# A change to a kernel

A Trainium2 kernel in raw Bass. Each change is traced through the code before it is run; then its result is given, and at the end why.

## The inputs

From the reference program:

~~~python
kernel_name = 'mk_adj_seq_d1_adj_r2_b36a2c'
~~~

The reference program's inputs, by name, type and shape:

~~~text
x: float32 [64, 128, 256]
adj: bool [64, 128, 128]
L0_gnn_ln1_g: float32 [256]
L0_gnn_ln1_b: float32 [256]
L0_gnn_ln2_g: float32 [256]
L0_gnn_ln2_b: float32 [256]
L0_gnn_Wq: float32 [256, 256]
L0_gnn_bq: float32 [256]
L0_gnn_Wk: float32 [256, 256]
L0_gnn_bk: float32 [256]
L0_gnn_Wv: float32 [256, 256]
L0_gnn_bv: float32 [256]
L0_gnn_Wo: float32 [256, 256]
L0_gnn_bo: float32 [256]
L0_gnn_W1: float32 [256, 1024]
L0_gnn_b1: float32 [1024]
L0_gnn_W2: float32 [1024, 256]
L0_gnn_b2: float32 [256]
~~~

## The kernel

This version passes the check below.

~~~python
from contextlib import ExitStack
import concourse.bass as bass
from concourse import mybir
F32 = mybir.dt.float32
F32R = mybir.dt.float32r
I32 = mybir.dt.int32
U8 = mybir.dt.uint8
ALU = mybir.AluOpType
ACT = mybir.ActivationFunctionType
P = 128
G = 4
HEADS = 8
EPS = 1e-5
MASKED = 1e30
RSQRT_GUESS = 1597463007.0
NEWTON = 3
RS_PARTS = 1 + NEWTON
RS_STEPS = 5 + 3 * NEWTON
BANK_COLS = 512
TA, TB, WA, WB = 4, 5, 6, 7
XT = 2
UP_BANKS = (WA, WB, TA, TB)
def wait(eng, sem, value):
    if isinstance(value, int) and value <= 0:
        return
    eng.wait_ge(sem, value)
def hold_for(eng, sem, value, passed):
    if isinstance(value, int):
        return wait(eng, sem, value)
    eng.wait_ge(sem, value)
    eng.sem_inc(passed, 1)
def graph_layer(nc, x, adj, ln1_g, ln1_b, ln2_g, ln2_b, Wq, bq, Wk, bk, Wv, bv, Wo, bo, W1, b1, W2, b2, out):
    B, S, H = x.shape
    FF = W1.shape[1]
    NG = B // G
    D = H // HEADS
    KC = H // P
    FC = FF // P
    R = P // D
    TOK = G * P
    SCALE = float(D) ** -0.5
    assert S == P and D == 32 and TOK == BANK_COLS and KC == 2
    with ExitStack() as ctx:
        def sb(name, shape, dt=F32):
            return ctx.enter_context(nc.sbuf_tensor(name, shape, dt))
        def sem(name):
            return ctx.enter_context(nc.semaphore(name))
        ps = ctx.enter_context(nc.psum_tensor("ps", [P, 8, BANK_COLS], F32))
        w_hi = sb("w_hi", [P, 4, KC, H], F32R)
        w_lo = sb("w_lo", [P, 4, KC, H], F32R)
        w1_hi = sb("w1_hi", [P, KC, FF], F32R)
        w1_lo = sb("w1_lo", [P, KC, FF], F32R)
        w2_hi = sb("w2_hi", [P, FC, H], F32R)
        w2_lo = sb("w2_lo", [P, FC, H], F32R)
        stage_a = sb("stage_a", [P, 4, KC, H])
        stage_b = sb("stage_b", [P, KC, FF])
        stage_c = sb("stage_c", [P, FC, H])
        g1c, b1c, g2c, b2c = (sb(n, [P, KC]) for n in ("g1c", "b1c", "g2c", "b2c"))
        bqkv = sb("bqkv", [P, 3, KC])
        bff = sb("bff", [P, FC])
        qkv_bias = sb("qkv_bias", [P, 3, KC])
        ff_bias = sb("ff_bias", [P, FC])
        v_bias_wide = sb("v_bias_wide", [P, KC, P])
        bo_row = sb("bo_row", [P, H])
        b2_row = sb("b2_row", [P, H])
        o_bias_row = sb("o_bias_row", [P, H])
        ident = sb("ident", [P, P])
        x_in = sb("x_in", [P, G, H])
        adj_in = sb("adj_in", [P, G, S], U8)
        mask = sb("mask", [P, G, S])
        x_res = sb("x_res", [P, G, H])
        x_hat = sb("x_hat", [P, G, H])
        xT_hi = sb("xT_hi", [P, KC, TOK], F32R)
        xT_lo = sb("xT_lo", [P, KC, TOK], F32R)
        qT = sb("qT", [P, KC, TOK])
        kT = sb("kT", [P, KC, TOK])
        v_sb = sb("v_sb", [P, G, H])
        masked = sb("masked", [P, 2, HEADS, S])
        row_max = sb("row_max", [P, 2, HEADS])
        neg_max = sb("neg_max", [P, 2, HEADS])
        prob = sb("prob", [P, 2, HEADS, S])
        row_sum = sb("row_sum", [P, 2, HEADS])
        inv_sum = sb("inv_sum", [P, 2, HEADS])
        prob_n = sb("prob_n", [P, 2, HEADS, S])
        pT = sb("pT", [P, HEADS, S])
        oT_hi = sb("oT_hi", [P, KC, P], F32R)
        oT_lo = sb("oT_lo", [P, KC, P], F32R)
        x2 = sb("x2", [P, G, H])
        x2_res = sb("x2_res", [P, G, H])
        x2_hat = sb("x2_hat", [P, G, H])
        x2T_hi = sb("x2T_hi", [P, KC, TOK], F32R)
        x2T_lo = sb("x2T_lo", [P, KC, TOK], F32R)
        h_f32 = sb("h_f32", [P, 2, TOK])
        h_hi = sb("h_hi", [P, FC, TOK], F32R)
        h_lo = sb("h_lo", [P, FC, TOK], F32R)
        y_out = sb("y_out", [P, G, H])
        st = [sb(f"st{n}", [P, G, 6]) for n in (1, 2)]
        mv = [sb(f"mv{n}", [P, G, 2]) for n in (1, 2)]
        neg_mu = [sb(f"neg_mu{n}", [P, G]) for n in (1, 2)]
        rstd = [sb(f"rstd{n}", [P, G]) for n in (1, 2)]
        rs_tmp = [[sb(f"rs_{t}{n}", [P, G]) for t in ("var_eps", "neg_half", "a")] for n in (1, 2)]
        half_bits = sb("half_bits", [P, G], I32)
        wa_in, wb_in, wc_in, vec_in = (sem(n) for n in ("wa_in", "wb_in", "wc_in", "vec_in"))
        x_loaded, adj_loaded, y_stored = (sem(n) for n in ("x_loaded", "adj_loaded", "y_stored"))
        ident_ready, bias_mm, bias_ready, wide_ready, orow_mm, orow_ready, w_ready, fold = (
            sem(n) for n in ("ident_ready", "bias_mm", "bias_ready", "wide_ready", "orow_mm", "orow_ready",
                             "w_ready", "fold"))
        pe_xT, pe_qk, pe_v, pe_score, pe_pT, pe_pv, pe_wo, pe_x2T, pe_w1, pe_w2 = (
            sem(n) for n in ("pe_xT", "pe_qk", "pe_v", "pe_score", "pe_pT", "pe_pv", "pe_wo", "pe_x2T",
                             "pe_w1", "pe_w2"))
        xT_hi_ok, qk_ok, exp_ok, x2T_hi_ok, h_f32_ok, h_hi_ok, pT_a_ok, oT_hi_ok = (
            sem(n) for n in ("xT_hi_ok", "qk_ok", "exp_ok", "x2T_hi_ok", "h_f32_ok", "h_hi_ok", "pT_a_ok",
                             "oT_hi_ok"))
        xT_lo_ok, v_ok, max_ok, neg_max_ok, inv_ok, x2T_lo_ok, h_lo_ok, pT_b_ok, oT_lo_ok, x2_ok, y_ok = (
            sem(n) for n in ("xT_lo_ok", "v_ok", "max_ok", "neg_max_ok", "inv_ok", "x2T_lo_ok", "h_lo_ok",
                             "pT_b_ok", "oT_lo_ok", "x2_ok", "y_ok"))
        stats_ok = [sem(f"stats{n}_ok") for n in (1, 2)]
        mv_ok = [sem(f"mv{n}_ok") for n in (1, 2)]
        rs_step = [sem(f"rs_step{n}") for n in (1, 2)]
        prob_n_ok, x_hat_ok, x_res_ok, x2_res_ok, x2_hat_ok, mask_ok = (
            sem(n) for n in ("prob_n_ok", "x_hat_ok", "x_res_ok", "x2_res_ok", "x2_hat_ok", "mask_ok"))
        pool_passed, dve_passed = sem("pool_passed"), sem("dve_passed")
        block = ctx.enter_context(nc.Block())
        @block.sync
        def _(sp):
            def load_group(i, first_graph):
                wait(sp, x_hat_ok, i * G)
                wait(sp, x_res_ok, i * G)
                wait(sp, mask_ok, i)
                sp.dma_start(x_in[:, :, :], x[bass.ds(first_graph, G)].rearrange("g p d -> p g d")).then_inc(x_loaded, 16)
                sp.dma_start(adj_in[:, :, :], adj[bass.ds(first_graph, G)].rearrange("g p d -> p g d")).then_inc(adj_loaded, 16)
            def store_group(m, first_graph):
                for j in range(G):
                    wait(sp, y_ok, 1 + m * G + (j + 1))
                    sp.dma_start(out[bass.ds(first_graph + j, 1)].rearrange("g p d -> p (g d)"),
                                 y_out[:, j, :]).then_inc(y_stored, 16)
            sp.sem_inc(y_stored, 1)
            sp.sem_inc(y_ok, 1)
            for n, w in enumerate((Wq, Wk, Wv, Wo)):
                sp.dma_start(stage_a[:, n, :, :], w.rearrange("(c p) n -> p c n", p=P)).then_inc(wa_in, 16)
            load_group(0, 0)
            sp.dma_start(stage_b[:, :, :], W1.rearrange("(c p) n -> p c n", p=P)).then_inc(wb_in, 16)
            sp.dma_start(stage_c[:, :, :], W2.rearrange("(c p) n -> p c n", p=P)).then_inc(wc_in, 16)
            load_group(1, G)
            with sp.Fori(1, NG - 1) as i:
                ahead = sp.snap(i * G + G)
                behind = [sp.snap(i * G - G + j) for j in range(G)]
                load_group(i + 1, ahead)
                for j in range(G):
                    sp.wait_ge(y_ok, 1 + i * G - G + (j + 1))
                    sp.dma_start(out[bass.ds(behind[j], 1)].rearrange("g p d -> p (g d)"),
                                 y_out[:, j, :]).then_inc(y_stored, 16)
            store_group(NG - 2, (NG - 2) * G)
            store_group(NG - 1, (NG - 1) * G)
            sp.wait_ge(y_stored, 1 + 16 * B)
        @block.tensor
        def _(pe):
            def split_mm(dst, pairs, before_lo=lambda: None):
                passes = [p for sh, sl, mh, ml in pairs for p in ((sh, mh), (sl, mh))]
                passes += [(sh, ml) for sh, sl, mh, ml in pairs]
                for n, (s, m) in enumerate(passes):
                    if n == 2 * len(pairs):
                        before_lo()
                    last = pe.matmul(dst, s, m, start=(n == 0), stop=(n == len(passes) - 1))
                return last
            def transpose_group(src, bank, done):
                for c in range(KC):
                    for j in range(G):
                        last = pe.transpose(ps[:, bank + c, j * P:(j + 1) * P], src[:, j, c * P:(c + 1) * P], ident[:, :])
                    last.then_inc(done, 1)
            def transpose_x(i):
                wait(pe, x_hat_ok, i * G + G)
                transpose_group(x_hat, XT, pe_xT)
            def q_k(i, products):
                for b in products:
                    n, c = divmod(b, KC)
                    cols = slice(c * P, (c + 1) * P)
                    if b == 0:
                        wait(pe, xT_hi_ok, i * KC + KC)
                        wait(pe, max_ok, i * G * KC)
                    split_mm(ps[:, b, :],
                             [(w_hi[:, n, k, cols], w_lo[:, n, k, cols], xT_hi[:, k, :], xT_lo[:, k, :])
                              for k in range(KC)], lambda: wait(pe, xT_lo_ok, i * KC + KC)).then_inc(pe_qk, 1)
            def values(i, graphs):
                for j in graphs:
                    if j == 0:
                        wait(pe, x2_ok, i * G)
                    if j == 1:
                        wait(pe, y_ok, 1 + i * G - G)
                    rows = slice(j * P, (j + 1) * P)
                    split_mm(ps[:, (WA, WB, TA, TB)[j], 0:H],
                             [(xT_hi[:, k, rows], xT_lo[:, k, rows], w_hi[:, 2, k, :], w_lo[:, 2, k, :])
                              for k in range(KC)]).then_inc(pe_v, 1)
            def scores(i, j):
                if j == 0:
                    wait(pe, qk_ok, i * 4 + 4)
                else:
                    wait(pe, max_ok, i * G * KC + j * KC)
                rows = slice(j * P, (j + 1) * P)
                for c in range(KC):
                    for r in range(R):
                        part = slice(r * D, (r + 1) * D)
                        last = pe.matmul(ps[:, r, c * P:(c + 1) * P], qT[part, c, rows], kT[part, c, rows],
                                         start=True, stop=True)
                last.then_inc(pe_score, 1)
            def transpose_probs(i, j):
                if j == 0:
                    wait(pe, v_ok, i * G + G)
                    wait(pe, h_hi_ok, i * FC)
                else:
                    wait(pe, oT_hi_ok, i * G + j)
                    wait(pe, oT_lo_ok, i * G + j)
                for c in range(KC):
                    wait(pe, prob_n_ok, i * G * KC + (j * KC + c + 1))
                    for r in range(R):
                        last = pe.transpose(ps[:, TA + c, r * P:(r + 1) * P], prob_n[:, j % 2, c * R + r, :], ident[:, :])
                    last.then_inc(pe_pT, 1)
            def attend(i, j):
                wait(pe, pT_a_ok, i * G + (j + 1))
                wait(pe, pT_b_ok, i * G + (j + 1))
                for c in range(KC):
                    for r in range(R):
                        h = c * R + r
                        last = pe.matmul(ps[r * D:(r + 1) * D, TA, c * P:(c + 1) * P], v_sb[:, j, h * D:(h + 1) * D],
                                         pT[:, h, :], start=True, stop=True)
                last.then_inc(pe_pv, 1)
            def project(i, j):
                wait(pe, oT_hi_ok, i * G + (j + 1))
                wait(pe, oT_lo_ok, i * G + (j + 1))
                wait(pe, x2_ok, i * G + j)
                split_mm(ps[:, WA, 0:H], [(oT_hi[:, k, :], oT_lo[:, k, :], w_hi[:, 3, k, :], w_lo[:, 3, k, :])
                                          for k in range(KC)]).then_inc(pe_wo, 1)
            def mlp_transpose(m, v_read):
                wait(pe, v_ok, v_read)
                wait(pe, x2_hat_ok, m * G + G)
                transpose_group(x2_hat, TA, pe_x2T)
            def mlp_up(m):
                wait(pe, x2T_hi_ok, m * KC + KC)
                for f in range(FC):
                    cols = slice(f * P, (f + 1) * P)
                    if f >= 4:
                        wait(pe, h_hi_ok, m * FC + (f - 3))
                    split_mm(ps[:, UP_BANKS[f % 4], :],
                             [(w1_hi[:, k, cols], w1_lo[:, k, cols], x2T_hi[:, k, :], x2T_lo[:, k, :])
                              for k in range(KC)], lambda: wait(pe, x2T_lo_ok, m * KC + KC)).then_inc(pe_w1, 1)
            def mlp_down(m, j, half=None):
                rows = slice(j * P, (j + 1) * P)
                passes = [p for f in range(FC) for p in ((h_hi[:, f, rows], w2_hi[:, f, :]),
                                                         (h_hi[:, f, rows], w2_lo[:, f, :]),
                                                         (h_lo[:, f, rows], w2_hi[:, f, :]))]
                first, end = {None: (0, 3 * FC), 0: (0, 3 * FC // 2), 1: (3 * FC // 2, 3 * FC)}[half]
                if first == 0:
                    wait(pe, h_hi_ok, m * FC + FC)
                    wait(pe, h_lo_ok, m * FC + FC)
                    wait(pe, y_ok, 1 + m * G + j)
                for n in range(first, end):
                    last = pe.matmul(ps[:, WB, 0:H], *passes[n], start=(n == 0), stop=(n == 3 * FC - 1))
                if end == 3 * FC:
                    last.then_inc(pe_w2, 1)
            def body(i, with_mlp, with_next):
                m = i - 1
                q_k(i, (0,))
                if with_mlp:
                    project(m, G - 1)
                q_k(i, (1, 2, 3))
                values(i, (0, 1))
                scores(i, 0)
                values(i, (2, 3))
                if with_mlp:
                    mlp_transpose(m, i * G + G)
                scores(i, 1)
                if with_mlp:
                    mlp_up(m)
                for j in range(G):
                    last = j == G - 1
                    if with_mlp and last:
                        mlp_down(m, j, 0)
                    transpose_probs(i, j)
                    if j >= 1:
                        project(i, j - 1)
                    if with_next and last:
                        transpose_x(i + 1)
                    if with_mlp:
                        mlp_down(m, j, 1 if last else None)
                    attend(i, j)
                    if j + 2 < G:
                        scores(i, j + 2)
            pe.wait_ge(wa_in, 64)
            pe.wait_ge(vec_in, 16 * 10)
            for n in range(3):
                for c in range(KC):
                    for k in range(KC):
                        pe.matmul(ps[:, 0, n * KC + c:n * KC + c + 1], stage_a[:, n, k, c * P:(c + 1) * P],
                                  b1c[:, k:k + 1], start=(k == 0), stop=(k == KC - 1))
            pe.wait_ge(wb_in, 16)
            for f in range(FC):
                for k in range(KC):
                    last = pe.matmul(ps[:, 0, 8 + f:9 + f], stage_b[:, k, f * P:(f + 1) * P], b2c[:, k:k + 1],
                                     start=(k == 0), stop=(k == KC - 1))
            last.then_inc(bias_mm, 1)
            pe.wait_ge(wide_ready, 1)
            for k in range(KC):
                last = pe.matmul(ps[:, 1, 0:H], v_bias_wide[:, k, :], stage_a[:, 3, k, :], start=(k == 0), stop=(k == KC - 1))
            last.then_inc(orow_mm, 1)
            pe.wait_ge(ident_ready, 2)
            pe.wait_ge(orow_ready, 1)
            pe.wait_ge(w_ready, 7)
            transpose_x(0)
            body(0, False, True)
            pe.wait_ge(w_ready, 11)
            with pe.Fori(1, NG - 1) as i:
                body(i, True, True)
            body(NG - 1, True, False)
            project(NG - 1, G - 1)
            mlp_transpose(NG - 1, NG * G)
            pe.wait_ge(x2_ok, NG * G)
            pe.wait_ge(y_ok, 1 + (NG - 1) * G)
            mlp_up(NG - 1)
            for j in range(G):
                mlp_down(NG - 1, j)
        @block.scalar
        def _(act):
            def copy_T(i, hi, bank, mm_done, done):
                for c in range(KC):
                    wait(act, mm_done, i * KC + (c + 1))
                    act.copy(hi[:, c, :], ps[:, bank + c, :]).then_inc(done, 1)
            def q_k(i):
                for n, dst in enumerate((qT, kT)):
                    for c in range(KC):
                        wait(act, pe_qk, i * 4 + (n * KC + c + 1))
                        act.activation(dst[:, c, :], ps[:, n * KC + c, :], ACT.Identity, bias=qkv_bias[:, n, c:c + 1],
                                       scale=(SCALE, 1.0)[n]).then_inc(qk_ok, 1)
            def exps(i, j, chunks=range(KC)):
                for c in chunks:
                    wait(act, neg_max_ok, i * G * KC + (j * KC + c + 1))
                    for h in range(c * R, (c + 1) * R):
                        last = act.activation(prob[:, j % 2, h, :], masked[:, j % 2, h, :], ACT.Exp,
                                              bias=neg_max[:, j % 2, h:h + 1], accum_out=row_sum[:, j % 2, h:h + 1])
                    last.then_inc(exp_ok, 1)
            def probs_T(i, j):
                wait(act, pe_pT, i * G * KC + (j * KC + 1))
                act.copy(pT[:, 0:R, :], ps[:, TA, :].rearrange("p (h q) -> p h q", h=R)).then_inc(pT_a_ok, 1)
            def attn_hi(i, j):
                wait(act, pe_pv, i * G + (j + 1))
                act.copy(oT_hi[:, :, :], ps[:, TA, 0:KC * P].rearrange("p (c q) -> p c q", c=KC)).then_inc(oT_hi_ok, 1)
            def gelus(m):
                for f in range(FC):
                    wait(act, pe_w1, m * FC + (f + 1))
                    if f >= 2:
                        wait(act, h_lo_ok, m * FC + (f - 1))
                    act.activation(h_f32[:, f % 2, :], ps[:, UP_BANKS[f % 4], :], ACT.Gelu,
                                   bias=ff_bias[:, f:f + 1]).then_inc(h_f32_ok, 1)
                    act.activation(h_hi[:, f, :], ps[:, UP_BANKS[f % 4], :], ACT.Gelu,
                                   bias=ff_bias[:, f:f + 1]).then_inc(h_hi_ok, 1)
            def body(i, with_mlp, with_next):
                q_k(i)
                exps(i, 0, (0,))
                if with_mlp:
                    copy_T(i - 1, x2T_hi, TA, pe_x2T, x2T_hi_ok)
                exps(i, 0, (1,))
                if with_mlp:
                    gelus(i - 1)
                for j in range(G):
                    probs_T(i, j)
                    if j + 1 < G:
                        exps(i, j + 1)
                    elif with_next:
                        copy_T(i + 1, xT_hi, XT, pe_xT, xT_hi_ok)
                    attn_hi(i, j)
            for t, src in ((g1c[:, :], ln1_g), (b1c[:, :], ln1_b), (g2c[:, :], ln2_g), (b2c[:, :], ln2_b), (bqkv[:, 0, :], bq),
                           (bqkv[:, 1, :], bk), (bqkv[:, 2, :], bv), (bff[:, :], b1)):
                act.dma_start(t, src.rearrange("(c p) -> p c", p=P), allow_slow_non_contiguous=True).then_inc(vec_in, 16)
            act.dma_start(bo_row[:, :], bo.partition_broadcast(P)).then_inc(vec_in, 16)
            act.dma_start(b2_row[:, :], b2.partition_broadcast(P)).then_inc(vec_in, 16)
            act.wait_ge(bias_ready, 3)
            copy_T(0, xT_hi, XT, pe_xT, xT_hi_ok)
            body(0, False, True)
            with act.Fori(1, NG - 1) as i:
                body(i, True, True)
            body(NG - 1, True, False)
            copy_T(NG - 1, x2T_hi, TA, pe_x2T, x2T_hi_ok)
            gelus(NG - 1)
        @block.vector
        def _(dve):
            def stats(ln, i, j, src):
                dve.bn_stats(st[ln][:, j, :], src[:, j, :]).then_inc(stats_ok[ln], 1)
                hold_for(dve, stats_ok[ln], i * G + (j + 1), dve_passed)
                dve.bn_aggr(mv[ln][:, j, :], st[ln][:, j, :]).then_inc(mv_ok[ln], 1)
            def rsqrt_var(ln, i, part):
                step = [0 if part == 0 else 5 + 3 * (part - 1)]
                def link(ins):
                    step[0] += 1
                    ins.then_inc(rs_step[ln], 1)
                    wait(dve, rs_step[ln], i * RS_STEPS + step[0])
                y, (ve, nh, a) = rstd[ln], rs_tmp[ln]
                if part == 0:
                    wait(dve, mv_ok[ln], i * G + G)
                    dve.tensor_scalar(neg_mu[ln][:, :], mv[ln][:, :, 0], -1.0, None, ALU.mult).then_inc(rs_step[ln], 1)
                    step[0] += 1
                    link(dve.tensor_scalar(ve[:, :], mv[ln][:, :, 1], EPS, None, ALU.add))
                    link(dve.tensor_scalar(half_bits[:, :], ve[:, :].bitcast(I32), 1, None, ALU.logical_shift_right))
                    link(dve.tensor_scalar(y[:, :].bitcast(I32), half_bits[:, :], -1.0, RSQRT_GUESS, ALU.mult, ALU.add))
                    link(dve.tensor_scalar(nh[:, :], ve[:, :], -0.5, None, ALU.mult))
                else:
                    link(dve.tensor_tensor(a[:, :], y[:, :], y[:, :], ALU.mult))
                    link(dve.tensor_tensor(a[:, :], a[:, :], nh[:, :], ALU.mult))
                    link(dve.scalar_tensor_tensor(out=y[:, :], in0=a[:, :], scalar=1.5, in1=y[:, :],
                                                  op0=ALU.add, op1=ALU.mult))
            def lo_T(i, lo, hi, bank, hi_ok, done):
                for c in range(KC):
                    wait(dve, hi_ok, i * KC + (c + 1))
                    dve.tensor_tensor(lo[:, c, :], ps[:, bank + c, :], hi[:, c, :], ALU.subtract).then_inc(done, 1)
            def values(i, graphs):
                for j in graphs:
                    wait(dve, pe_v, i * G + (j + 1))
                    dve.tensor_copy(v_sb[:, j, :], ps[:, (WA, WB, TA, TB)[j], 0:H]).then_inc(v_ok, 1)
            def maxima(i, j):
                if j == 0:
                    wait(dve, mask_ok, i + 1)
                hold_for(dve, pe_score, i * G + (j + 1), dve_passed)
                for c in range(KC):
                    for r in range(R):
                        h = c * R + r
                        last = dve.tensor_tensor_reduce(masked[:, j % 2, h, :], ps[:, r, c * P:(c + 1) * P], mask[:, j, :],
                                                        1.0, -3.0e38, ALU.add, ALU.max, row_max[:, j % 2, h:h + 1])
                    last.then_inc(max_ok, 1)
                    wait(dve, max_ok, i * G * KC + (j * KC + c + 1))
                    dve.tensor_scalar(neg_max[:, j % 2, c * R:(c + 1) * R], row_max[:, j % 2, c * R:(c + 1) * R], -1.0, None,
                                      ALU.mult).then_inc(neg_max_ok, 1)
            def inverse(i, j, c):
                wait(dve, exp_ok, i * G * KC + (j * KC + c + 1))
                hs = slice(c * R, (c + 1) * R)
                dve.reciprocal(inv_sum[:, j % 2, hs], row_sum[:, j % 2, hs]).then_inc(inv_ok, 1)
            def probs_T(i, j):
                wait(dve, pe_pT, i * G * KC + (j * KC + KC))
                dve.tensor_copy(pT[:, R:2 * R, :], ps[:, TB, :].rearrange("p (h q) -> p h q", h=R)).then_inc(pT_b_ok, 1)
            def attn_lo(i, j):
                wait(dve, oT_hi_ok, i * G + (j + 1))
                dve.tensor_tensor(oT_lo[:, :, :], ps[:, TA, 0:KC * P].rearrange("p (c q) -> p c q", c=KC),
                                  oT_hi[:, :, :], ALU.subtract).then_inc(oT_lo_ok, 1)
            def residual(i, j):
                wait(dve, pe_wo, i * G + (j + 1))
                if j == 0:
                    wait(dve, x_res_ok, i * G + G)
                    wait(dve, x2_hat_ok, i * G)
                    wait(dve, x2_res_ok, i * G)
                dve.tensor_tensor(x2[:, j, :], ps[:, WA, 0:H], x_res[:, j, :], ALU.add).then_inc(x2_ok, 1)
                wait(dve, x2_ok, i * G + (j + 1))
                stats(1, i, j, x2)
            def gelu_lo(m, meanwhile=lambda f: None):
                for f in range(FC):
                    wait(dve, h_hi_ok, m * FC + (f + 1))
                    dve.tensor_tensor(h_lo[:, f, :], h_f32[:, f % 2, :], h_hi[:, f, :], ALU.subtract).then_inc(h_lo_ok, 1)
                    meanwhile(f)
            def finish(m, j):
                wait(dve, pe_w2, m * G + (j + 1))
                wait(dve, x2_res_ok, m * G + (j + 1))
                wait(dve, y_stored, 1 + m * G * 16)
                dve.tensor_tensor(y_out[:, j, :], ps[:, WB, 0:H], x2_res[:, j, :], ALU.add).then_inc(y_ok, 1)
            def ln1_stats(i, j):
                if j == 0:
                    wait(dve, x_loaded, (i + 1) * 16)
                    wait(dve, x_hat_ok, i * G)
                stats(0, i, j, x_in)
            def next_ln1(i, f):
                if f < G:
                    ln1_stats(i + 1, f)
                else:
                    rsqrt_var(0, i + 1, f - G)
            def body(i, with_mlp, with_next):
                m = i - 1
                if with_mlp:
                    residual(m, G - 1)
                    for part in range(RS_PARTS):
                        rsqrt_var(1, m, part)
                values(i, (0, 1))
                maxima(i, 0)
                values(i, (2, 3))
                if with_mlp:
                    lo_T(m, x2T_lo, x2T_hi, TA, x2T_hi_ok, x2T_lo_ok)
                maxima(i, 1)
                for c in range(KC):
                    inverse(i, 0, c)
                meanwhile = (lambda f: next_ln1(i, f)) if with_next else (lambda f: None)
                if with_mlp:
                    gelu_lo(m, meanwhile)
                else:
                    for f in range(FC):
                        meanwhile(f)
                for j in range(G):
                    last = j == G - 1
                    probs_T(i, j)
                    if j >= 1:
                        residual(i, j - 1)
                    if last:
                        if with_next:
                            lo_T(i + 1, xT_lo, xT_hi, XT, xT_hi_ok, xT_lo_ok)
                        attn_lo(i, j)
                        if with_mlp:
                            finish(m, j)
                    else:
                        inverse(i, j + 1, 0)
                        if with_mlp:
                            finish(m, j)
                        inverse(i, j + 1, 1)
                        attn_lo(i, j)
                    if j + 2 < G:
                        maxima(i, j + 2)
            for j in range(G):
                ln1_stats(0, j)
            for part in range(RS_PARTS):
                rsqrt_var(0, 0, part)
            dve.wait_ge(wa_in, 64)
            dve.wait_ge(vec_in, 16 * 10)
            for n in range(3):
                for k in range(KC):
                    dve.tensor_scalar(w_hi[:, n, k, :], stage_a[:, n, k, :], g1c[:, k:k + 1], None, ALU.mult).then_inc(fold, 1)
            dve.tensor_copy(w_hi[:, 3, :, :], stage_a[:, 3, :, :]).then_inc(fold, 1)
            dve.wait_ge(fold, 7)
            for n in range(3):
                for k in range(KC):
                    dve.scalar_tensor_tensor(out=w_lo[:, n, k, :], in0=stage_a[:, n, k, :], scalar=g1c[:, k:k + 1],
                                             in1=w_hi[:, n, k, :], op0=ALU.mult, op1=ALU.subtract).then_inc(w_ready, 1)
            dve.tensor_tensor(w_lo[:, 3, :, :], stage_a[:, 3, :, :], w_hi[:, 3, :, :], ALU.subtract).then_inc(w_ready, 1)
            dve.wait_ge(bias_mm, 1)
            dve.tensor_tensor(qkv_bias[:, :, :], ps[:, 0, 0:3 * KC].rearrange("p (n c) -> p n c", n=3), bqkv[:, :, :],
                              ALU.add).then_inc(bias_ready, 1)
            dve.tensor_tensor(ff_bias[:, :], ps[:, 0, 8:8 + FC], bff[:, :], ALU.add).then_inc(bias_ready, 1)
            dve.wait_ge(bias_ready, 2)
            dve.tensor_scalar(qkv_bias[:, 0, :], qkv_bias[:, 0, :], SCALE, None, ALU.mult).then_inc(bias_ready, 1)
            dve.tensor_copy(v_bias_wide[:, :, :], qkv_bias[:, 2, :].unsqueeze(2).broadcast_to([P, KC, P])).then_inc(wide_ready, 1)
            dve.wait_ge(orow_mm, 1)
            dve.tensor_tensor(o_bias_row[:, :], ps[:, 1, 0:H], bo_row[:, :], ALU.add).then_inc(orow_ready, 1)
            dve.wait_ge(wb_in, 16)
            for k in range(KC):
                dve.tensor_scalar(w1_hi[:, k, :], stage_b[:, k, :], g2c[:, k:k + 1], None, ALU.mult).then_inc(fold, 1)
            dve.wait_ge(wc_in, 16)
            for k in range(2):
                half = slice(k * FC // 2, (k + 1) * FC // 2)
                dve.tensor_copy(w2_hi[:, half, :], stage_c[:, half, :]).then_inc(fold, 1)
            dve.wait_ge(fold, 11)
            for k in range(KC):
                dve.scalar_tensor_tensor(out=w1_lo[:, k, :], in0=stage_b[:, k, :], scalar=g2c[:, k:k + 1],
                                         in1=w1_hi[:, k, :], op0=ALU.mult, op1=ALU.subtract).then_inc(w_ready, 1)
            for k in range(2):
                half = slice(k * FC // 2, (k + 1) * FC // 2)
                dve.tensor_tensor(w2_lo[:, half, :], stage_c[:, half, :], w2_hi[:, half, :], ALU.subtract).then_inc(w_ready, 1)
            lo_T(0, xT_lo, xT_hi, XT, xT_hi_ok, xT_lo_ok)
            body(0, False, True)
            with dve.Fori(1, NG - 1) as i:
                body(i, True, True)
            body(NG - 1, True, False)
            residual(NG - 1, G - 1)
            for part in range(RS_PARTS):
                rsqrt_var(1, NG - 1, part)
            lo_T(NG - 1, x2T_lo, x2T_hi, TA, x2T_hi_ok, x2T_lo_ok)
            gelu_lo(NG - 1)
            for j in range(G):
                finish(NG - 1, j)
        @block.gpsimd
        def _(pool):
            def hold(sem, value):
                hold_for(pool, sem, value, pool_passed)
            def make_mask(i):
                hold(adj_loaded, (i + 1) * 16)
                hold(max_ok, i * G * KC)
                nc.gpsimd.tensor_scalar(mask[:, :, :], adj_in[:, :, :], MASKED, -MASKED, ALU.mult, ALU.add).then_inc(mask_ok, 1)
            def apply_ln(ln, i, dst, src, done):
                hold(rs_step[ln], (i + 1) * RS_STEPS)
                for j in range(G):
                    nc.gpsimd.tensor_scalar(dst[:, j, :], src[:, j, :], neg_mu[ln][:, j:j + 1], rstd[ln][:, j:j + 1],
                                            ALU.add, ALU.mult).then_inc(done, 1)
            def ln1(i):
                hold(pe_xT, i * KC)
                apply_ln(0, i, x_hat, x_in, x_hat_ok)
            def add_o_bias(i, j):
                wait(pool, x2_ok, i * G + (j - G + 1))
                nc.gpsimd.tensor_tensor(x_res[:, j, :], x_in[:, j, :], o_bias_row[:, :], ALU.add).then_inc(x_res_ok, 1)
            def normalise(i, j):
                for c in range(KC):
                    wait(pool, inv_ok, i * G * KC + (j * KC + c + 1))
                    hs = slice(c * R, (c + 1) * R)
                    nc.gpsimd.tensor_tensor(prob_n[:, j % 2, hs, :], prob[:, j % 2, hs, :],
                                            inv_sum[:, j % 2, hs].unsqueeze(2).broadcast_to([P, R, S]), ALU.mult).then_inc(prob_n_ok, 1)
            def add_b2(i, j):
                wait(pool, x2_ok, i * G + (j + 1))
                wait(pool, y_ok, 1 + i * G + (j - G + 1))
                nc.gpsimd.tensor_tensor(x2_res[:, j, :], x2[:, j, :], b2_row[:, :], ALU.add).then_inc(x2_res_ok, 1)
            def body(i, with_next):
                normalise(i, 0)
                normalise(i, 1)
                if with_next:
                    ln1(i + 1)
                normalise(i, 2)
                add_b2(i, 0)
                if with_next:
                    add_o_bias(i + 1, 0)
                normalise(i, 3)
                if with_next:
                    make_mask(i + 1)
                for j in range(1, G):
                    add_b2(i, j)
                    if with_next:
                        add_o_bias(i + 1, j)
                hold(pe_x2T, i * KC)
                apply_ln(1, i, x2_hat, x2, x2_hat_ok)
            nc.gpsimd.memset(ident[:, :], 0.0).then_inc(ident_ready, 1)
            pool.wait_ge(ident_ready, 1)
            nc.gpsimd.affine_select(out=ident[:, :], in_=ident[:, :], compare_op=ALU.not_equal, fill=1.0, base=0,
                                    pattern=[[-1, P]], channel_multiplier=1).then_inc(ident_ready, 1)
            ln1(0)
            make_mask(0)
            pool.wait_ge(orow_ready, 1)
            for j in range(G):
                add_o_bias(0, j)
            body(0, True)
            with pool.Fori(1, NG - 1) as i:
                body(i, True)
            body(NG - 1, False)
_INS = ["x", "adj"] + ["L0_gnn_" + n for n in ("ln1_g", "ln1_b", "ln2_g", "ln2_b", "Wq", "bq", "Wk", "bk", "Wv", "bv",
                                               "Wo", "bo", "W1", "b1", "W2", "b2")]
def kernel(**inputs):
    import numpy as _np
    import concourse.bacc as _bacc
    from concourse import mybir as _mybir
    from concourse.bass_utils import run_bass_kernel_spmd as _run
    nc = _bacc.Bacc("TRN2", target_bir_lowering=False, num_devices=1)
    arrays, args = {}, []
    for name in _INS:
        a = _np.ascontiguousarray(inputs[name])
        arrays[f"in_{name}"] = a
        args.append(nc.dram_tensor(f"in_{name}", a.shape, _mybir.dt.from_np(a.dtype), kind="ExternalInput").ap())
    out = nc.dram_tensor("out_0", arrays["in_x"].shape, _mybir.dt.float32, kind="ExternalOutput").ap()
    graph_layer(nc, *args, out)
    r = _run(nc, [arrays], core_ids=[0])
    return r.results[0]["out_0"]
~~~

## The check

Each version is built for the chip and then run in the instruction-level simulator with its race detector on. The run must end, and the outputs must be finite and agree with the reference within bounds. A version can fail by a data race, a semaphore race, a deadlock, NaN or inf, wrong values, a read of memory that it has not written, or a refusal by the build. The simulator fills memory that was never written with NaN and refuses most reads of bytes that still belong to an earlier tile. The race detector takes semaphore waits and drains, with what follows from them, as order. Queue order serves between TensorE's matmuls and transposes, except in the row-tile case below; on another engine it does not order a compute instruction's write after an earlier compute instruction's read, whatever the distance. It also counts as data races, when nothing orders them, two engines on one PSUM bank and 32-partition quadrant, reads included; two matmuls from different row tiles of one tiling mode into one bank and quadrant; and two Pool instructions in which different Q7 cores both read or both write the same 16 partitions, the cores being counted from each operand's start partition. A wait on an engine's compute instruction covers its earlier compute instructions. Most reads of SBUF or PSUM bytes last written under another tensor's name are refused, padding included.

## Change 1, to the kernel above

~~~diff
--- before.py
+++ after.py
@@ -19,7 +19,7 @@
 BANK_COLS = 512
 TA, TB, WA, WB = 4, 5, 6, 7
 XT = 2
-UP_BANKS = (WA, WB, TA, TB)
+UP_BANKS = (WA, WB, TA, TB, 0, 1, 2, 3)
 def wait(eng, sem, value):
     if isinstance(value, int) and value <= 0:
         return
@@ -105,6 +105,7 @@
         ident_ready, bias_mm, bias_ready, wide_ready, orow_mm, orow_ready, w_ready, fold = (
             sem(n) for n in ("ident_ready", "bias_mm", "bias_ready", "wide_ready", "orow_mm", "orow_ready",
                              "w_ready", "fold"))
+        ff_bias_ready = sem("ff_bias_ready")
         pe_xT, pe_qk, pe_v, pe_score, pe_pT, pe_pv, pe_wo, pe_x2T, pe_w1, pe_w2 = (
             sem(n) for n in ("pe_xT", "pe_qk", "pe_v", "pe_score", "pe_pT", "pe_pv", "pe_wo", "pe_x2T",
                              "pe_w1", "pe_w2"))
@@ -114,11 +115,12 @@
         xT_lo_ok, v_ok, max_ok, neg_max_ok, inv_ok, x2T_lo_ok, h_lo_ok, pT_b_ok, oT_lo_ok, x2_ok, y_ok = (
             sem(n) for n in ("xT_lo_ok", "v_ok", "max_ok", "neg_max_ok", "inv_ok", "x2T_lo_ok", "h_lo_ok",
                              "pT_b_ok", "oT_lo_ok", "x2_ok", "y_ok"))
+        x2_hat_b_ok = sem("x2_hat_b_ok")
         stats_ok = [sem(f"stats{n}_ok") for n in (1, 2)]
         mv_ok = [sem(f"mv{n}_ok") for n in (1, 2)]
         rs_step = [sem(f"rs_step{n}") for n in (1, 2)]
-        prob_n_ok, x_hat_ok, x_res_ok, x2_res_ok, x2_hat_ok, mask_ok = (
-            sem(n) for n in ("prob_n_ok", "x_hat_ok", "x_res_ok", "x2_res_ok", "x2_hat_ok", "mask_ok"))
+        prob_n_ok, x_hat_ok, x_res_ok, x2_res_ok, x2_hat_a_ok, mask_ok = (
+            sem(n) for n in ("prob_n_ok", "x_hat_ok", "x_res_ok", "x2_res_ok", "x2_hat_a_ok", "mask_ok"))
         pool_passed, dve_passed = sem("pool_passed"), sem("dve_passed")
         block = ctx.enter_context(nc.Block())
         @block.sync
@@ -136,9 +138,9 @@
                                  y_out[:, j, :]).then_inc(y_stored, 16)
             sp.sem_inc(y_stored, 1)
             sp.sem_inc(y_ok, 1)
+            load_group(0, 0)
             for n, w in enumerate((Wq, Wk, Wv, Wo)):
                 sp.dma_start(stage_a[:, n, :, :], w.rearrange("(c p) n -> p c n", p=P)).then_inc(wa_in, 16)
-            load_group(0, 0)
             sp.dma_start(stage_b[:, :, :], W1.rearrange("(c p) n -> p c n", p=P)).then_inc(wb_in, 16)
             sp.dma_start(stage_c[:, :, :], W2.rearrange("(c p) n -> p c n", p=P)).then_inc(wc_in, 16)
             load_group(1, G)
@@ -196,6 +198,8 @@
                     wait(pe, qk_ok, i * 4 + 4)
                 else:
                     wait(pe, max_ok, i * G * KC + j * KC)
+                    if j == 2:
+                        wait(pe, h_hi_ok, i * FC)
                 rows = slice(j * P, (j + 1) * P)
                 for c in range(KC):
                     for r in range(R):
@@ -206,7 +210,7 @@
             def transpose_probs(i, j):
                 if j == 0:
                     wait(pe, v_ok, i * G + G)
-                    wait(pe, h_hi_ok, i * FC)
+                    wait(pe, h_hi_ok, i * FC - 4)
                 else:
                     wait(pe, oT_hi_ok, i * G + j)
                     wait(pe, oT_lo_ok, i * G + j)
@@ -232,15 +236,16 @@
                                           for k in range(KC)]).then_inc(pe_wo, 1)
             def mlp_transpose(m, v_read):
                 wait(pe, v_ok, v_read)
-                wait(pe, x2_hat_ok, m * G + G)
+                wait(pe, x2_hat_a_ok, m * 2 + 2)
+                wait(pe, x2_hat_b_ok, m * 2 + 2)
                 transpose_group(x2_hat, TA, pe_x2T)
-            def mlp_up(m):
+            def mlp_up(m, scores_read):
                 wait(pe, x2T_hi_ok, m * KC + KC)
                 for f in range(FC):
                     cols = slice(f * P, (f + 1) * P)
-                    if f >= 4:
-                        wait(pe, h_hi_ok, m * FC + (f - 3))
-                    split_mm(ps[:, UP_BANKS[f % 4], :],
+                    if f == 4:
+                        wait(pe, max_ok, scores_read)
+                    split_mm(ps[:, UP_BANKS[f], :],
                              [(w1_hi[:, k, cols], w1_lo[:, k, cols], x2T_hi[:, k, :], x2T_lo[:, k, :])
                               for k in range(KC)], lambda: wait(pe, x2T_lo_ok, m * KC + KC)).then_inc(pe_w1, 1)
             def mlp_down(m, j, half=None):
@@ -250,10 +255,12 @@
                                                          (h_lo[:, f, rows], w2_hi[:, f, :]))]
                 first, end = {None: (0, 3 * FC), 0: (0, 3 * FC // 2), 1: (3 * FC // 2, 3 * FC)}[half]
                 if first == 0:
-                    wait(pe, h_hi_ok, m * FC + FC)
-                    wait(pe, h_lo_ok, m * FC + FC)
                     wait(pe, y_ok, 1 + m * G + j)
                 for n in range(first, end):
+                    if j == 0 and n % 3 == 0:
+                        wait(pe, h_hi_ok, m * FC + (n // 3 + 1))
+                    if j == 0 and n % 3 == 2:
+                        wait(pe, h_lo_ok, m * FC + (n // 3 + 1))
                     last = pe.matmul(ps[:, WB, 0:H], *passes[n], start=(n == 0), stop=(n == 3 * FC - 1))
                 if end == 3 * FC:
                     last.then_inc(pe_w2, 1)
@@ -270,7 +277,7 @@
                     mlp_transpose(m, i * G + G)
                 scores(i, 1)
                 if with_mlp:
-                    mlp_up(m)
+                    mlp_up(m, i * G * KC + 2 * KC)
                 for j in range(G):
                     last = j == G - 1
                     if with_mlp and last:
@@ -285,29 +292,30 @@
                     attend(i, j)
                     if j + 2 < G:
                         scores(i, j + 2)
+            pe.wait_ge(ident_ready, 2)
+            transpose_x(0)
             pe.wait_ge(wa_in, 64)
             pe.wait_ge(vec_in, 16 * 10)
             for n in range(3):
                 for c in range(KC):
                     for k in range(KC):
-                        pe.matmul(ps[:, 0, n * KC + c:n * KC + c + 1], stage_a[:, n, k, c * P:(c + 1) * P],
-                                  b1c[:, k:k + 1], start=(k == 0), stop=(k == KC - 1))
-            pe.wait_ge(wb_in, 16)
-            for f in range(FC):
-                for k in range(KC):
-                    last = pe.matmul(ps[:, 0, 8 + f:9 + f], stage_b[:, k, f * P:(f + 1) * P], b2c[:, k:k + 1],
-                                     start=(k == 0), stop=(k == KC - 1))
+                        last = pe.matmul(ps[:, TA, n * KC + c:n * KC + c + 1], stage_a[:, n, k, c * P:(c + 1) * P],
+                                         b1c[:, k:k + 1], start=(k == 0), stop=(k == KC - 1))
             last.then_inc(bias_mm, 1)
             pe.wait_ge(wide_ready, 1)
             for k in range(KC):
-                last = pe.matmul(ps[:, 1, 0:H], v_bias_wide[:, k, :], stage_a[:, 3, k, :], start=(k == 0), stop=(k == KC - 1))
+                last = pe.matmul(ps[:, TB, 0:H], v_bias_wide[:, k, :], stage_a[:, 3, k, :], start=(k == 0), stop=(k == KC - 1))
             last.then_inc(orow_mm, 1)
-            pe.wait_ge(ident_ready, 2)
+            pe.wait_ge(w_ready, 7)
             pe.wait_ge(orow_ready, 1)
-            pe.wait_ge(w_ready, 7)
-            transpose_x(0)
             body(0, False, True)
             pe.wait_ge(w_ready, 11)
+            for f in range(FC):
+                for k in range(KC):
+                    last = pe.matmul(ps[:, WB, f:f + 1], stage_b[:, k, f * P:(f + 1) * P], b2c[:, k:k + 1],
+                                     start=(k == 0), stop=(k == KC - 1))
+            last.then_inc(bias_mm, 1)
+            pe.wait_ge(ff_bias_ready, 1)
             with pe.Fori(1, NG - 1) as i:
                 body(i, True, True)
             body(NG - 1, True, False)
@@ -315,7 +323,7 @@
             mlp_transpose(NG - 1, NG * G)
             pe.wait_ge(x2_ok, NG * G)
             pe.wait_ge(y_ok, 1 + (NG - 1) * G)
-            mlp_up(NG - 1)
+            mlp_up(NG - 1, NG * G * KC)
             for j in range(G):
                 mlp_down(NG - 1, j)
         @block.scalar
@@ -348,9 +356,9 @@
                     wait(act, pe_w1, m * FC + (f + 1))
                     if f >= 2:
                         wait(act, h_lo_ok, m * FC + (f - 1))
-                    act.activation(h_f32[:, f % 2, :], ps[:, UP_BANKS[f % 4], :], ACT.Gelu,
+                    act.activation(h_f32[:, f % 2, :], ps[:, UP_BANKS[f], :], ACT.Gelu,
                                    bias=ff_bias[:, f:f + 1]).then_inc(h_f32_ok, 1)
-                    act.activation(h_hi[:, f, :], ps[:, UP_BANKS[f % 4], :], ACT.Gelu,
+                    act.activation(h_hi[:, f, :], ps[:, UP_BANKS[f], :], ACT.Gelu,
                                    bias=ff_bias[:, f:f + 1]).then_inc(h_hi_ok, 1)
             def body(i, with_mlp, with_next):
                 q_k(i)
@@ -372,9 +380,10 @@
                 act.dma_start(t, src.rearrange("(c p) -> p c", p=P), allow_slow_non_contiguous=True).then_inc(vec_in, 16)
             act.dma_start(bo_row[:, :], bo.partition_broadcast(P)).then_inc(vec_in, 16)
             act.dma_start(b2_row[:, :], b2.partition_broadcast(P)).then_inc(vec_in, 16)
-            act.wait_ge(bias_ready, 3)
             copy_T(0, xT_hi, XT, pe_xT, xT_hi_ok)
+            act.wait_ge(bias_ready, 2)
             body(0, False, True)
+            act.wait_ge(ff_bias_ready, 1)
             with act.Fori(1, NG - 1) as i:
                 body(i, True, True)
             body(NG - 1, True, False)
@@ -442,11 +451,16 @@
                 wait(dve, pe_wo, i * G + (j + 1))
                 if j == 0:
                     wait(dve, x_res_ok, i * G + G)
-                    wait(dve, x2_hat_ok, i * G)
+                    wait(dve, x2_hat_a_ok, i * 2)
                     wait(dve, x2_res_ok, i * G)
                 dve.tensor_tensor(x2[:, j, :], ps[:, WA, 0:H], x_res[:, j, :], ALU.add).then_inc(x2_ok, 1)
                 wait(dve, x2_ok, i * G + (j + 1))
                 stats(1, i, j, x2)
+            def x2_hat_b(i):
+                wait(dve, pe_x2T, i * KC)
+                for j in (2, 3):
+                    dve.tensor_scalar(x2_hat[:, j, :], x2[:, j, :], neg_mu[1][:, j:j + 1], rstd[1][:, j:j + 1],
+                                      ALU.add, ALU.mult).then_inc(x2_hat_b_ok, 1)
             def gelu_lo(m, meanwhile=lambda f: None):
                 for f in range(FC):
                     wait(dve, h_hi_ok, m * FC + (f + 1))
@@ -463,16 +477,31 @@
                     wait(dve, x_hat_ok, i * G)
                 stats(0, i, j, x_in)
             def next_ln1(i, f):
-                if f < G:
-                    ln1_stats(i + 1, f)
-                else:
-                    rsqrt_var(0, i + 1, f - G)
+                if f < RS_PARTS:
+                    rsqrt_var(0, i + 1, f)
+            def split_mlp_weights():
+                dve.wait_ge(wb_in, 16)
+                for k in range(KC):
+                    dve.tensor_scalar(w1_hi[:, k, :], stage_b[:, k, :], g2c[:, k:k + 1], None, ALU.mult).then_inc(fold, 1)
+                dve.wait_ge(wc_in, 16)
+                for k in range(2):
+                    half = slice(k * FC // 2, (k + 1) * FC // 2)
+                    dve.tensor_copy(w2_hi[:, half, :], stage_c[:, half, :]).then_inc(fold, 1)
+                dve.wait_ge(fold, 11)
+                for k in range(KC):
+                    dve.scalar_tensor_tensor(out=w1_lo[:, k, :], in0=stage_b[:, k, :], scalar=g2c[:, k:k + 1],
+                                             in1=w1_hi[:, k, :], op0=ALU.mult, op1=ALU.subtract).then_inc(w_ready, 1)
+                for k in range(2):
+                    half = slice(k * FC // 2, (k + 1) * FC // 2)
+                    dve.tensor_tensor(w2_lo[:, half, :], stage_c[:, half, :], w2_hi[:, half, :],
+                                      ALU.subtract).then_inc(w_ready, 1)
             def body(i, with_mlp, with_next):
                 m = i - 1
                 if with_mlp:
                     residual(m, G - 1)
                     for part in range(RS_PARTS):
                         rsqrt_var(1, m, part)
+                    x2_hat_b(m)
                 values(i, (0, 1))
                 maxima(i, 0)
                 values(i, (2, 3))
@@ -481,12 +510,16 @@
                 maxima(i, 1)
                 for c in range(KC):
                     inverse(i, 0, c)
+                if with_next:
+                    for j in range(G):
+                        ln1_stats(i + 1, j)
                 meanwhile = (lambda f: next_ln1(i, f)) if with_next else (lambda f: None)
                 if with_mlp:
                     gelu_lo(m, meanwhile)
                 else:
                     for f in range(FC):
                         meanwhile(f)
+                    split_mlp_weights()
                 for j in range(G):
                     last = j == G - 1
                     probs_T(i, j)
@@ -522,37 +555,25 @@
                     dve.scalar_tensor_tensor(out=w_lo[:, n, k, :], in0=stage_a[:, n, k, :], scalar=g1c[:, k:k + 1],
                                              in1=w_hi[:, n, k, :], op0=ALU.mult, op1=ALU.subtract).then_inc(w_ready, 1)
             dve.tensor_tensor(w_lo[:, 3, :, :], stage_a[:, 3, :, :], w_hi[:, 3, :, :], ALU.subtract).then_inc(w_ready, 1)
+            lo_T(0, xT_lo, xT_hi, XT, xT_hi_ok, xT_lo_ok)
             dve.wait_ge(bias_mm, 1)
-            dve.tensor_tensor(qkv_bias[:, :, :], ps[:, 0, 0:3 * KC].rearrange("p (n c) -> p n c", n=3), bqkv[:, :, :],
+            dve.tensor_tensor(qkv_bias[:, :, :], ps[:, TA, 0:3 * KC].rearrange("p (n c) -> p n c", n=3), bqkv[:, :, :],
                               ALU.add).then_inc(bias_ready, 1)
-            dve.tensor_tensor(ff_bias[:, :], ps[:, 0, 8:8 + FC], bff[:, :], ALU.add).then_inc(bias_ready, 1)
-            dve.wait_ge(bias_ready, 2)
+            dve.wait_ge(bias_ready, 1)
+            dve.tensor_copy(v_bias_wide[:, :, :], qkv_bias[:, 2, :].unsqueeze(2).broadcast_to([P, KC, P])).then_inc(wide_ready, 1)
             dve.tensor_scalar(qkv_bias[:, 0, :], qkv_bias[:, 0, :], SCALE, None, ALU.mult).then_inc(bias_ready, 1)
-            dve.tensor_copy(v_bias_wide[:, :, :], qkv_bias[:, 2, :].unsqueeze(2).broadcast_to([P, KC, P])).then_inc(wide_ready, 1)
             dve.wait_ge(orow_mm, 1)
-            dve.tensor_tensor(o_bias_row[:, :], ps[:, 1, 0:H], bo_row[:, :], ALU.add).then_inc(orow_ready, 1)
-            dve.wait_ge(wb_in, 16)
-            for k in range(KC):
-                dve.tensor_scalar(w1_hi[:, k, :], stage_b[:, k, :], g2c[:, k:k + 1], None, ALU.mult).then_inc(fold, 1)
-            dve.wait_ge(wc_in, 16)
-            for k in range(2):
-                half = slice(k * FC // 2, (k + 1) * FC // 2)
-                dve.tensor_copy(w2_hi[:, half, :], stage_c[:, half, :]).then_inc(fold, 1)
-            dve.wait_ge(fold, 11)
-            for k in range(KC):
-                dve.scalar_tensor_tensor(out=w1_lo[:, k, :], in0=stage_b[:, k, :], scalar=g2c[:, k:k + 1],
-                                         in1=w1_hi[:, k, :], op0=ALU.mult, op1=ALU.subtract).then_inc(w_ready, 1)
-            for k in range(2):
-                half = slice(k * FC // 2, (k + 1) * FC // 2)
-                dve.tensor_tensor(w2_lo[:, half, :], stage_c[:, half, :], w2_hi[:, half, :], ALU.subtract).then_inc(w_ready, 1)
-            lo_T(0, xT_lo, xT_hi, XT, xT_hi_ok, xT_lo_ok)
+            dve.tensor_tensor(o_bias_row[:, :], ps[:, TB, 0:H], bo_row[:, :], ALU.add).then_inc(orow_ready, 1)
             body(0, False, True)
+            dve.wait_ge(bias_mm, 2)
+            dve.tensor_tensor(ff_bias[:, :], ps[:, WB, 0:FC], bff[:, :], ALU.add).then_inc(ff_bias_ready, 1)
             with dve.Fori(1, NG - 1) as i:
                 body(i, True, True)
             body(NG - 1, True, False)
             residual(NG - 1, G - 1)
             for part in range(RS_PARTS):
                 rsqrt_var(1, NG - 1, part)
+            x2_hat_b(NG - 1)
             lo_T(NG - 1, x2T_lo, x2T_hi, TA, x2T_hi_ok, x2T_lo_ok)
             gelu_lo(NG - 1)
             for j in range(G):
@@ -565,14 +586,14 @@
                 hold(adj_loaded, (i + 1) * 16)
                 hold(max_ok, i * G * KC)
                 nc.gpsimd.tensor_scalar(mask[:, :, :], adj_in[:, :, :], MASKED, -MASKED, ALU.mult, ALU.add).then_inc(mask_ok, 1)
-            def apply_ln(ln, i, dst, src, done):
+            def apply_ln(ln, i, dst, src, graphs, done):
                 hold(rs_step[ln], (i + 1) * RS_STEPS)
-                for j in range(G):
+                for j in graphs:
                     nc.gpsimd.tensor_scalar(dst[:, j, :], src[:, j, :], neg_mu[ln][:, j:j + 1], rstd[ln][:, j:j + 1],
                                             ALU.add, ALU.mult).then_inc(done, 1)
             def ln1(i):
                 hold(pe_xT, i * KC)
-                apply_ln(0, i, x_hat, x_in, x_hat_ok)
+                apply_ln(0, i, x_hat, x_in, range(G), x_hat_ok)
             def add_o_bias(i, j):
                 wait(pool, x2_ok, i * G + (j - G + 1))
                 nc.gpsimd.tensor_tensor(x_res[:, j, :], x_in[:, j, :], o_bias_row[:, :], ALU.add).then_inc(x_res_ok, 1)
@@ -603,7 +624,7 @@
                     if with_next:
                         add_o_bias(i + 1, j)
                 hold(pe_x2T, i * KC)
-                apply_ln(1, i, x2_hat, x2, x2_hat_ok)
+                apply_ln(1, i, x2_hat, x2, (0, 1), x2_hat_a_ok)
             nc.gpsimd.memset(ident[:, :], 0.0).then_inc(ident_ready, 1)
             pool.wait_ge(ident_ready, 1)
             nc.gpsimd.affine_select(out=ident[:, :], in_=ident[:, :], compare_op=ALU.not_equal, fill=1.0, base=0,
~~~

### Trace

1. The hunks, in order.
   - UP_BANKS grows to eight entries, adding banks 0-3.
   - New semaphore `ff_bias_ready`. `x2_hat_ok` becomes `x2_hat_a_ok` (Pool, graphs 0, 1) and `x2_hat_b_ok` (DVE, graphs 2, 3).
   - SP loads group 0 before the weights.
   - `scores` at j=2 waits `h_hi_ok` i*FC. `transpose_probs` at j=0 waits i*FC-4.
   - `mlp_transpose` waits both halves. `mlp_up` drops its `h_hi_ok` waits and gains one `max_ok` wait at f=4.
   - `mlp_down` replaces its two full waits by per-f waits at j=0.
   - PE prologue: `transpose_x(0)` first, the bias products in TA and TB, and the FF bias products in WB after `body(0)`.
   - Epilogue: `mlp_up(NG - 1, NG * G * KC)`.
   - ACT: bank index f, `bias_ready` 2, a wait on `ff_bias_ready`.
   - DVE: `x2_hat_b`, LN1 statistics moved earlier, `split_mlp_weights` in body 0, `lo_T(0)` earlier.
   - Pool: `apply_ln` takes a graph list.

2. FC. The old `next_ln1` called f < G for statistics, then `rsqrt_var` part f-4 up to 3, with f in range(FC) and all RS_STEPS needed, so FC is at least 8; parts above 3 would break the count. FC = 8, and `UP_BANKS[f]` stays in range.

3. Semaphore split. Pool adds 2 per group to `x2_hat_a_ok`, DVE 2 to `x2_hat_b_ok`; PE waits m*2+2 on each. Does `x2_hat_b` overwrite x2_hat rows PE still reads? `wait(dve, pe_x2T, i * KC)` closes that. It reads `neg_mu` and `rstd` after the last `link` wait. `residual(i, 2)` later overwrites x2 row 2, read by DVE itself: a write after a read on DVE needs a wait or an explicit drain. PE waits `x2_hat_b_ok` in `mlp_transpose`, then increments `pe_score` in `scores(i, 1)`, and DVE waits that in `maxima(i, 1)` before any `residual(i, .)`. Ordered. Pool's reads of rows 0, 1 are covered by `wait(dve, x2_hat_a_ok, i * 2)`.

4. Prologue. PE: `ident_ready`, `transpose_x(0)` into banks 2, 3, then bias columns into TA. Pool's `ln1(0)` needs only DVE's first statistics, and DVE runs those first, with x loaded first. ACT copies xT_hi before waiting for bias; DVE's `lo_T(0)` needs only that copy. No cycle. DVE reads TA after `bias_mm` 1; `v_bias_wide` reads slice 2 after `bias_ready` 1, while the scale rewrites slice 0: disjoint. `bias_ready` reaches 2, matching ACT. TB is read before `orow_ready`, which PE awaits. `values(0, .)` then reuses TA and TB safely.

5. FF bias. `split_mlp_weights` runs only in body 0, raising `fold` to 11 and `w_ready` to 11. PE then writes WB; its previous reader is DVE's `v_sb` copy, and `wait(pe, v_ok, i * G + G)` in `transpose_probs(0, 0)` covers it. DVE reads WB after `bias_mm` 2, and PE and ACT both wait `ff_bias_ready`.

6. LN1 statistics moved ahead of `gelu_lo`. In body i they need `x_loaded` (i+2)*16. SP's load of i+1 waits for group i's `x_hat`, `x_res` and mask, all from Pool's body i-1, whose furthest dependence is `residual(i-1, 3)` at the head of DVE's body i. That precedes the statistics, so no deadlock.

7. `mlp_up` inside the loop, i=1, m=0. f=0..3 write banks 6, 7, 4, 5: the v copies are done (`v_ok` 8), and the x2T reads are done by `x2T_lo_ok` in f=0. f=4..7 write banks 0-3, last read by `maxima(1, 1)`: the wait is 8+4 = 12, exactly its count. `scores(1, 2)` writes banks 0-3 after `h_hi_ok` 8, so ACT's eight gelus have finished. `transpose_x(2)` into banks 2, 3 comes later still. A middle trip shifts every count alike.

8. Does `mlp_down(0, 0)` in body 1 write WB while gelu f=1 reads it? Its own first wait is `h_hi_ok` m*FC+1 = 1, covering f=0 only. But `transpose_probs(1, 0)` stands before it and waits 8-4 = 4, covering f=0..3, including WB (f=1). Closed in the body. The n%3 waits cover each h_hi and h_lo slice before use: n=0, 1 read `h_hi[0]`, n=2 reads `h_lo[0]` after count 1. For j≥1 PE has already waited for everything.

9. The epilogue has no `transpose_probs`. Its sequence is `mlp_up(NG - 1, NG * G * KC)` and straight on `mlp_down(NG - 1, 0)`. With m = NG-1, `mlp_up` at f=1 writes bank 7 (WB) and increments `pe_w1`; ACT then runs two activations on `ps[:, UP_BANKS[f], :]` = bank 7, the second raising `h_hi_ok` to m*8+2. PE meanwhile passes f=4 on `max_ok`, already full, and finishes f=7 with no wait on any gelu.

10. Then `mlp_down` j=0: `y_ok` 1+m*4 (already awaited), then at n=0 `wait(pe, h_hi_ok, m * FC + 1)`, which only gelu f=0 need meet. `pe.matmul(ps[:, WB, 0:H], ..., start=(n == 0))` writes bank 7; n=1 writes it again. The next PE wait is n=2 on `h_lo_ok` m*8+1, satisfied by DVE after f=0; only n=3 waits m*8+2. Is anything else ordering n=0 after ACT's f=1 reads? `x2T_lo_ok`, `x2_ok`, `y_ok` and `max_ok` are all earlier events on other engines, and ACT's wait on `pe_w1` orders only the up product before the read. Nothing orders them.

11. For this pair the old code was closed by lines now removed, among them the f≥4 waits (f=5 waited count 2) and the full `h_hi_ok` m*FC+FC at `first == 0`. The accesses are a TensorE write and ScalarE reads of one bank across all quadrants, and the write also replaces columns 0:256 of the f=1 product. The Trainium skill's PSUM page states that a TensorE write and a ScalarE access on one bank and quadrant are not arbitrated and raise a collision.

12. Other epilogue banks: after `mlp_up`, banks 0-6 are not rewritten. ACT's gelu f=1 probably finishes before PE gets through f=7, so values may well come out right and nothing hangs; the missing order remains, and the race detector goes by waits. No other fault was found. The forecast is a data race on PSUM bank WB between the first epilogue `mlp_down` matmuls and the gelu of f=1.

Verdict before the run: it fails with a data race (chance of passing: 6 in 100).

### Result

The version failed with a data race.

~~~text
PsumBankConflict: PSUM bank conflict (core 0): PE WRITE(ps) and the earlier Activation READ(ps) both use PSUM bank 7, partitions 0-31, and nothing orders them: the earlier instruction is Activation instruction #1022 and engine PE is only synchronized with Activation instructions through #1020.
Prior Instruction I-1862 : ACT Activation out=[dt.float32r@h_hi_set+512:[[4096, 128], [1, 512]]] in=[dt.float32@ps_set+3584:[[4096, 128], [1, 512]], dt.float32@ff_bias_set+1:[[8, 128], [1, 1]], 1, 0] func=ActivationFunctionType.Gelu  update:S[h_hi_ok]++1
Current Instruction I-1384 :  PE Matmult wait:S[h_hi_ok]>=121 out=[dt.float32@ps_set+3584:[[4096, 128], [1, 256]]] in=[dt.float32r@w2_hi_set:[[2048, 128], [1, 256]], dt.float32r@h_hi_set:[[4096, 128], [1, 128]]] start_tensor_calc=True stop_tensor_calc=False tile_size=(128, 128) tile_position=(0, 0) 
~~~

## Trying a fix

Step 10 found this. The message's `h_hi_ok` 121 is m*FC+1 with m=15: PE reaches Activation #1020, while #1022, gelu f=1, reads bank 7. A repair owes count m*FC+2 before `mlp_down`, only in the epilogue, since `transpose_probs` supplies m*FC+4 in the body.

~~~diff
--- before.py
+++ after.py
@@ -325,4 +325,5 @@
             pe.wait_ge(y_ok, 1 + (NG - 1) * G)
             mlp_up(NG - 1, NG * G * KC)
+            pe.wait_ge(h_hi_ok, (NG - 1) * FC + 2)
             for j in range(G):
                 mlp_down(NG - 1, j)
~~~

Count 122 comes from the second activation of f=1, and it covers both reads of bank 7 before PE overwrites the product. Those gelus need only `pe_w1` increments already issued, so no cycle arises. Later waits on `h_hi_ok` are unchanged, and later increments follow the counted ones on ACT. Banks 0-6 are not written again in the epilogue. A fault hidden in the last products or stores remains possible but looks unlikely. Chance of passing: 94 in 100.

The patched version passed the check.

The run confirms that the added `pe.wait_ge` gives the missing order; the patched version was not run on a chip. It cures the fault with no more order than the first write of bank 7 needs. The program gives up the overlap of products n=0 to 2 with gelu f=1, in the epilogue; n=3 already waited for that count. The per-f waits and eight banks stay.

## Why change 1 failed

The rule comes from the message and from the Trainium skill's PSUM page: a TensorE write and a ScalarE read in one bank and quadrant are not arbitrated, and overlap raises an error and can return wrong data. Before the change, `mlp_up`'s `f >= 4` waits or `mlp_down`'s full wait would each have ordered the first `mlp_down` product after the gelu of f=1. A run on the chip could end in that error or with wrong values; whether the two accesses meet in time was not run.

The trace in hindsight. The forecast was right. Steps 9 and 10 decided it, and they hold: the epilogue lacks `transpose_probs`, and n=0 waits for the first gelu alone. Step 12's remark that the gelu "probably finishes" first is a guess that no run shows. Step 8 calls `h_hi_ok` the first wait of `mlp_down`; the wait on `y_ok` stands before it, but PE has already passed that count in `values`, and it orders none of this group's gelus. The patched version adds one wait in the epilogue and passes, so no other fault stood in the way; the trace named no second one.

To carry over. When a change replaces a full wait by per-slice waits, check every caller, the epilogue included, for PSUM banks that the old wait also freed: the first slice's data being ready does not show that another slice's reader has left the bank to be written.
